# Decoder block: windowed self-attention, masked cross-attention and routed experts, in pairs

A Trainium2 kernel in raw Bass, and a series of changes to it. Each change is traced through the code, then its result is given.

The kernel takes eight sequences as four pairs, and each pair passes a self stage, a cross stage and an experts stage. Every engine has its own instruction stream: `self_stage(0)` first, then a loop of `PAIRS - 1` turns of `cross_stage(i)`, `self_stage(i + 1)` and `experts_stage(i)`, then the last cross and experts stages; gpsimd has `inverse_deviation(0, j)` in the place of a self stage. The sync engine moves data, the tensor engine multiplies into the eight banks of `ps`, the scalar engine takes exponentials and copies, the vector engine does norms, maxima and routing, and gpsimd supplies `rstd`, `v2`, `wu` and `du`. Single buffers such as `x_in`, `xn` and `rstd` are reused for every pair. Semaphores that only rise order all of it, most waits asking for a count worked out from the pair index, with 16 added per DMA.

## The inputs

The reference program's inputs, by name, type and shape:

~~~text
x: float32 [8, 128, 256]
ctx_2048: float32 [8, 128, 256]
mask_Bx1x2048_fk1: float32 [8, 1, 256]
L0_attn_w_qkv: float32 [768, 256]
L0_attn_w_out: float32 [256, 256]
L0_attn_w_c1: float32 [64, 256]
L0_attn_w_c2: float32 [1, 64]
L0_xattn_Wq: float32 [128, 128]
L0_xattn_bq: float32 [128]
L0_xattn_Wk: float32 [128, 128]
L0_xattn_bk: float32 [128]
L0_xattn_Wv: float32 [128, 128]
L0_xattn_bv: float32 [128]
L0_ffn_expert_bias: float32 [8]
L0_ffn_gate_w: float32 [8, 256]
L0_ffn_w1: float32 [8, 128, 256]
L0_ffn_w2: float32 [8, 256, 128]
L0_ffn_w3: float32 [8, 128, 256]
L0_ffn_sw1: float32 [128, 256]
L0_ffn_sw2: float32 [256, 128]
L0_ffn_sw3: float32 [128, 256]
~~~

## The kernel

This version passes the check below. Parts that the changes do not touch are left out, as marked.

~~~python
from contextlib import ExitStack
import concourse.bass as bass
from concourse import mybir
import numpy as np
F32 = mybir.dt.float32
BF16 = mybir.dt.bfloat16
ALU = mybir.AluOpType
ACT = mybir.ActivationFunctionType
AX = mybir.AxisListType
P = 128
B, D = 8, 256
PAIRS = B // 2
H = 16
HD1, HD2 = D // H, P // H
E = 8
KT = D // P
WINDOW = 64
NEG = 1.0e6
MASKED = -1.0e30
EPS = 1e-5
COMBOS = ((0, 1, 2, 0, 1, 0), (0, 0, 0, 1, 1, 2))
MASK_ROW, MASK_ROWS = len(COMBOS[0]) * HD2, 12
MAX_ROW = 96
A_ROWS, B_ROWS = MAX_ROW, MAX_ROW + 3
A0, A1, B0, B1, PV, F0, F1 = 0, 1, 2, 3, 4, 6, 7
ORDER = (E,) + tuple(range(E))
class Chain:
    def __init__(self, engine, sem, links):
        self.engine, self.sem, self.links = engine, sem, links
    def start(self, turn):
        self.base, self.n = turn * self.links, 0
    def link(self, instruction):
        instruction.then_inc(self.sem, 1)
        self.n += 1
        self.engine.wait_ge(self.sem, self.base + self.n)
    def end(self):
        assert self.n == self.links, self.n
def decoder(nc, x, ctx_in, mask, wqkv, wout, wq, wk, wv, bq, bk, bv, ebias, gate, w13, w2,
            cos, sin, keep_qk, keep_kq, ident, lower, out):
    with ExitStack() as stack:
        def sb(name, shape, dt=F32):
            return stack.enter_context(nc.sbuf_tensor(name, shape, dt))
        def sem(name):
            return stack.enter_context(nc.semaphore(name))
        ps = stack.enter_context(nc.psum_tensor("ps", [P, 8, 512], F32))
# ... lines 46 to 133 left out
        d_parts1 = nc.dram_tensor("d_parts1", [3, 2, 2, P, D], BF16).ap()
        d_parts2 = nc.dram_tensor("d_parts2", [2, 3, 2, P, D], BF16).ap()
        d_mT1 = nc.dram_tensor("d_mT1", [3 * H, D], BF16).ap()
        d_mT2 = nc.dram_tensor("d_mT2", [2, 3 * H, D], BF16).ap()
        d_o1 = nc.dram_tensor("d_o1", [H, 32, D], F32).ap()
        d_o2 = nc.dram_tensor("d_o2", [2, H, 16, D], F32).ap()
        d_mrow = nc.dram_tensor("d_mrow", [2, B, MASK_ROWS, D], BF16).ap()
        d_g = nc.dram_tensor("d_g", [E, D], F32).ap()
# ... lines 142 to 146 left out
        mall_ld = sem("mall_ld")
        fills = sem("fills")
        consts = sem("consts")
        mrow_chain = sem("mrow_chain")
# ... lines 151 to 183 left out
        oproj = sem("oproj")
        x1_ready = sem("x1_ready")
        ln2_chain = sem("ln2_chain")
        xn2_ready = sem("xn2_ready")
        mbcs_ready = sem("mbcs_ready")
        proj2 = sem("proj2")
        q2_done = sem("q2_done")
        qk2_done = sem("qk2_done")
        v2t_ready = sem("v2t_ready")
        v2_ready = sem("v2_ready")
        high2 = sem("high2")
        rest2_ready = sem("rest2_ready")
# ... lines 196 to 203 left out
        mT2_ps = sem("mT2_ps")
        mT2_sb = sem("mT2_sb")
        mT2_st = sem("mT2_st")
        mrow2_ld = [sem(f"mrow2_ld{a}") for a in range(2)]
        sb2 = sem("sb2")
        exp2 = sem("exp2")
        pv2g = sem("pv2g")
        o2_sb = sem("o2_sb")
        o2_st = sem("o2_st")
        o2_ld = [sem(f"o2_ld{a}") for a in range(2)]
        x2_chain = sem("x2_chain")
        x2_ready = sem("x2_ready")
        ln3_chain = sem("ln3_chain")
        xn3_ready = sem("xn3_ready")
        xT3_ps = sem("xT3_ps")
        xT3_sb = sem("xT3_sb")
        logits = sem("logits")
# ... lines 221 to 234 left out
        down = sem("down")
        x3_ready = sem("x3_ready")
        out_st = sem("out_st")
        block = stack.enter_context(nc.Block())
        N_STACK1 = 16 * 2 * len(COMBOS[0])
        N_STACK2 = 16 * (2 * len(COMBOS[0]) + 2)
        FIRST, REST = 6, 12
        @block.sync
        def _(sp):
            def load_x(j):
                sp.dma_start(x_in[:], x[bass.ds(2 * j, 2)].rearrange("a s d -> s a d")).then_inc(x_ld, 16)
            def load_ctx(i):
                sp.dma_start(ctx_sb[:], ctx_in[bass.ds(2 * i, 2)].rearrange("a s d -> s a d")).then_inc(ctx_ld, 16)
                sp.dma_start(m_bc[:], mask[bass.ds(2 * i, 2)].rearrange("a o t -> o a t").broadcast_to([P, 2, D])
                             ).then_inc(mbc_ld, 16)
                for a in range(2):
                    sp.dma_start(m_col[:, a, :], mask[bass.ds(2 * i + a, 1)].rearrange("a o (k p) -> p (a o k)", p=P),
                                 allow_slow_non_contiguous=True).then_inc(mbc_ld, 16)
            load_x(0)
            sp.dma_start(id_f[:], ident).then_inc(ld_first, 16)
            sp.dma_start(wqkv_sb[:], wqkv.rearrange("(k p) n -> p k n", p=P)).then_inc(ld_first, 16)
# ... lines 256 to 284 left out
            def self_max(j):
                sp.wait_ge(mT1_sb, j + 1)
                sp.dma_start(d_mT1, mT1[:]).then_inc(mT1_st, 16)
                sp.wait_ge(mT1_st, 16 * (j + 1))
                sp.dma_start(stack1[0][MAX_ROW:B_ROWS].rearrange("c h s -> c (h s)"),
                             d_mT1.rearrange("(c h) s -> c (h s)", h=H)).then_inc(mrow1_ld, 16)
# ... lines 291 to 311 left out
            def cross_mask_rows(i):
                for a in range(2):
                    for n in range(2):
                        rows = d_mrow[n, bass.ds(2 * i + a, 1)].rearrange("a r (o t) -> (a r) o t", o=1)
                        sp.dma_start(stack2[a][n][MASK_ROW:MASK_ROW + MASK_ROWS],
                                     rows.broadcast_to([MASK_ROWS, H, D])).then_inc(stack2_ld[a], 16)
            def cross_max(i, a):
                sp.wait_ge(mT2_sb, 2 * i + a + 1)
                sp.dma_start(d_mT2[a], mT2[:, a, :]).then_inc(mT2_st, 16)
                sp.wait_ge(mT2_st, 16 * (2 * i + a + 1))
                sp.dma_start(stack2[a][0][MAX_ROW:B_ROWS].rearrange("c h t -> c (h t)"),
                             d_mT2[a].rearrange("(c h) t -> c (h t)", h=H)).then_inc(mrow2_ld[a], 16)
            def cross_out(i, a):
                sp.wait_ge(o2_sb, 2 * i + a + 1)
                for q in range(4):
                    sp.dma_start(d_o2[a].rearrange("(g q) r t -> q r g t", q=4)[q],
                                 o2[32 * q:32 * q + 16]).then_inc(o2_st, 16)
                sp.wait_ge(o2_st, 64 * (2 * i + a + 1))
                sp.dma_start(o2d[:, a, :], d_o2[a, :, 0:HD2, :]).then_inc(o2_ld[a], 16)
                sp.dma_start(o2s[:, a, :], d_o2[a, :, HD2:2 * HD2, :]).then_inc(o2_ld[a], 16)
            def self_stage(j):
                self_stacks(j)
                self_max(j)
                self_out(j)
            def cross_stage(i):
                sp.wait_ge(exp2, 32 * i)
                cross_mask_rows(i)
                cross_stacks(i)
                cross_max(i, 0)
                cross_max(i, 1)
                cross_out(i, 0)
                cross_out(i, 1)
            def experts_stage(i):
                sp.wait_ge(gT_sb, i + 1)
                sp.dma_start(d_g, gT[:]).then_inc(gT_st, 16)
                sp.wait_ge(gT_st, 16 * (i + 1))
                sp.dma_start(g_bc[:].rearrange("p e t -> p (e t)"),
                             d_g.rearrange("(o e) t -> o (e t)", o=1).broadcast_to([P, E * D])).then_inc(g_ld, 16)
                sp.wait_ge(x3_ready, i + 1)
                sp.dma_start(out[bass.ds(2 * i, 2)].rearrange("a s d -> s a d"), x3[:]).then_inc(out_st, 16)
            self_stage(0)
            sp.wait_ge(mrow_st, 32)
            with sp.Fori(0, PAIRS - 1) as i:
                sp.wait_ge(x1_ready, i + 1)
                load_x(i + 1)
                cross_stage(i)
                self_stage(i + 1)
                sp.wait_ge(v2_ready, i + 1)
                sp.wait_ge(x2_ready, 2 * i + 2)
                load_ctx(i + 1)
                experts_stage(i)
            cross_stage(PAIRS - 1)
            experts_stage(PAIRS - 1)
            sp.wait_ge(out_st, 16 * PAIRS)
        @block.tensor
        def _(pe):
            def self_project(j):
                pe.wait_ge(xn1_ready, j + 1)
                pe.wait_ge(exp2, 32 * j)
                for k in range(KT):
                    for a in range(2):
                        mm = pe.transpose(ps[:, B0, D * k + P * a:D * k + P * (a + 1)],
                                          xn[:, a, P * k:P * (k + 1)], id_f[:])
                mm.then_inc(xT1_ps, 1)
                pe.wait_ge(xT1_sb, j + 1)
                pe.wait_ge(mT2_sb, 2 * j)
                for n, bank in enumerate((A0, A1, B0, B1)):
                    for t in range(2):
                        for k in range(KT):
                            mm = pe.matmul(ps[:, bank, D * t:D * (t + 1)],
                                           wqkv_sb[:, k, D * n + P * t:D * n + P * (t + 1)], xn1T[:, k, :],
                                           start=(k == 0), stop=(k == KT - 1))
                    mm.then_inc(proj1, 1)
                pe.wait_ge(o2_sb, 2 * j)
                for a in range(2):
                    for k in range(KT):
                        mm = pe.matmul(ps[:, PV, D * a:D * (a + 1)], xn1T[:, k, P * a:P * (a + 1)],
                                       wqkv_sb[:, k, 4 * D:5 * D], start=(k == 0), stop=(k == KT - 1))
                mm.then_inc(proj1, 1)
            def self_scores(j):
                pe.wait_ge(stack1_ld, N_STACK1 * (j + 1))
                for c in range(8):
                    a, h0 = c // 4, 4 * (c % 4)
                    if c < 2:
                        pe.wait_ge(rope_read, 4 * j + 2)
                    else:
                        pe.wait_ge(max1_done, 8 * j + c - 1)
                    bank = ps[:, A0 + c % 2, :]
# ... lines 400 to 412 left out
            def self_values(j):
                pe.wait_ge(mrow1_ld, 16 * (j + 1))
                pe.wait_ge(rope_read, 4 * j + 4)
                pe.wait_ge(v1_ready, j + 1)
                def scores(c):
                    a, h0 = c % 2, 4 * (c // 2)
                    if c >= 2:
                        pe.wait_ge(exp1, 8 * j + c - 1)
                    bank = ps[:, B0 + c % 2, :]
                    pe.matmul(bank, id_b[:], keep_sb[:, 1].rearrange("p g s -> p (g s)"), start=True, stop=False,
                              skip_group_check=True)
                    for n in range(4):
                        cols = slice(P * a, P * (a + 1))
                        mm = pe.matmul(bank[:, P * n:P * (n + 1)], stack1[1][0:B_ROWS, h0 + n, cols],
                                       stack1[0][0:B_ROWS, h0 + n, cols], start=False, stop=(n == 3),
                                       skip_group_check=True)
                    mm.then_inc(sb1, 1)
                def values(c):
                    a, g = c % 2, c // 2
                    pe.wait_ge(exp1, 8 * j + c + 1)
                    for n in range(4):
                        at = D * (g % 2) + P * a
                        mm = pe.matmul(ps[32 * n:32 * n + 32, PV + g // 2, at:at + P], v1[:, a, 4 * g + n, :],
                                       prob1[:, c % 4, P * n:P * (n + 1)], start=True, stop=True)
                    mm.then_inc(pv1, 1)
                scores(0)
                for c in range(8):
                    if c < 7:
                        scores(c + 1)
                    values(c)
            def self_project_out(j):
                pe.wait_ge(attn_ready, j + 1)
                pe.wait_ge(mT1_sb, j + 1)
                for a in range(2):
                    for k in range(KT):
                        mm = pe.matmul(ps[:, A0, D * a:D * (a + 1)], attnT[:, k, P * a:P * (a + 1)],
                                       wout_sb[:, k, :], start=(k == 0), stop=(k == KT - 1))
                mm.then_inc(oproj, 1)
            def cross_project(i):
                pe.wait_ge(xn2_ready, i + 1)
                pe.wait_ge(ctx_ld, 16 * (i + 1))
                pe.wait_ge(x1_ready, i + 1)
                pe.wait_ge(exp1, 8 * (i + 1))
                for a in range(2):
                    pe.matmul(ps[:, A0 + a, 0:D], wx_sb[:, 0, :], xn[:, a, :], start=True, stop=True)
                    pe.matmul(ps[:, A0 + a, D:2 * D], wx_sb[:, 1, :], ctx_sb[:, a, :],
                              start=True, stop=True).then_inc(proj2, 1)
                for n in range(4):
                    mm = pe.matmul(ps[:, B0, P * n:P * (n + 1)], ctx_sb[:, n // 2, P * (n % 2):P * (n % 2 + 1)],
                                   wx_sb[:, 2, :], start=True, stop=True)
                mm.then_inc(proj2, 1)
            def cross_max_scores(i, a, chunks):
                for c in chunks:
# ... lines 466 to 486 left out
            def cross_exp_scores(i, a, g):
# ... lines 488 to 491 left out
                for h in range(4 * g, 4 * g + 4):
                    u = 16 * a + h
                    if u >= 2:
                        pe.wait_ge(exp2, 32 * i + u - 1)
                    for t in range(2):
                        mm = pe.matmul(ps[:, B0 + h % 2, D * t:D * (t + 1)],
# ... lines 498 to 500 left out
            def cross_values(i, a, g):
                pe.wait_ge(exp2, 32 * i + 16 * a + 4 * g + 4)
                if g == 0:
                    pe.wait_ge(v2_ready, i + 1)
                    if a == 0:
                        pe.wait_ge(mT2_sb, 2 * i + 1)
                    else:
                        pe.wait_ge(o2_sb, 2 * i + 1)
                for t in range(2):
                    for n in range(4):
                        h = 4 * g + n
                        mm = pe.matmul(ps[32 * n:32 * n + 32, PV + g // 2, D * (g % 2):D * (g % 2 + 1)],
                                       v2[:, 2 * a + t, h, :], prob2[:, h % 8, D * t:D * (t + 1)],
                                       start=(t == 0), stop=(t == 1))
                mm.then_inc(pv2g, 1)
            def experts_prepare(i):
                pe.wait_ge(xn3_ready, i + 1)
                for k in range(KT):
                    for a in range(2):
                        mm = pe.transpose(ps[:, F0, D * k + P * a:D * k + P * (a + 1)],
                                          xn[:, a, P * k:P * (k + 1)], id_f[:])
                mm.then_inc(xT3_ps, 1)
                pe.wait_ge(xT3_sb, i + 1)
                pe.wait_ge(x3_ready, i)
                for a in range(2):
                    for k in range(KT):
                        mm = pe.matmul(ps[:, F1, E * a:E * (a + 1)], xn3T[:, k, P * a:P * (a + 1)], gate_sb[:, k, :],
                                       start=(k == 0), stop=(k == KT - 1))
                mm.then_inc(logits, 1)
            def expert_up(i, n):
                e, u = ORDER[n], 9 * i + n
                if n > 0:
                    pe.wait_ge(u_ready, u)
                for w in range(2):
                    for k in range(KT):
                        mm = pe.matmul(ps[:, F0, D * w:D * (w + 1)], w13_sb[:, e, k, w, :], xn3T[:, k, :],
                                       start=(k == 0), stop=(k == KT - 1))
                mm.then_inc(up, 1)
# ... lines 539 to 552 left out
            def self_stage(j):
                self_project(j)
                self_scores(j)
                self_values(j)
                self_project_out(j)
            def cross_stage(i):
                cross_project(i)
                cross_max_scores(i, 0, range(16))
                cross_max_scores(i, 1, range(4))
                cross_turn_max(i, 0)
                cross_max_scores(i, 1, range(4, 14))
                cross_exp_scores(i, 0, 0)
                cross_max_scores(i, 1, range(14, 16))
                cross_exp_scores(i, 0, 1)
                cross_values(i, 0, 0)
                cross_turn_max(i, 1)
                for g in (1, 2):
                    cross_exp_scores(i, 0, g + 1)
                    cross_values(i, 0, g)
                cross_values(i, 0, 3)
                for g in range(4):
                    cross_exp_scores(i, 1, g)
                    if g:
                        cross_values(i, 1, g - 1)
                cross_values(i, 1, 3)
            def experts_stage(i):
                experts_prepare(i)
                expert_up(i, 0)
                experts_turn_gates(i)
                for n in range(1, E + 1):
                    expert_up(i, n)
                    expert_down(i, n - 1)
                expert_down(i, E)
            pe.wait_ge(ld_first, 16 * FIRST)
            pe.wait_ge(consts, 2)
            pe.wait_ge(fills, 15)
            self_project(0)
            self_scores(0)
            self_values(0)
            pe.wait_ge(ld_rest, 16 * REST)
            self_project_out(0)
            with pe.Fori(0, PAIRS - 1) as i:
                cross_stage(i)
                self_stage(i + 1)
                experts_stage(i)
            cross_stage(PAIRS - 1)
            experts_stage(PAIRS - 1)
        @block.scalar
        def _(act):
            def self_stage(j):
                act.wait_ge(xT1_ps, j + 1)
                act.copy(xn1T[:].rearrange("p k s -> p (k s)"), ps[:, B0, :]).then_inc(xT1_sb, 1)
                act.wait_ge(proj1, 5 * j + 5)
                act.copy(v1[:, :, :, 0:HD1], ps[:, PV, :].rearrange("p (a h d) -> p a h d", a=2, h=H)
                         ).then_inc(v1_ready, 1)
                act.wait_ge(rope_done, 2 * j + 2)
                act.copy(parts1[:, 0], qk1[:]).then_inc(high1, 1)
                act.wait_ge(rest1_ready, j + 1)
                act.copy(parts1[:, 1], rest1[:]).then_inc(mid1, 1)
                act.wait_ge(mT1_ps, j + 1)
                act.copy(mT1[:], ps[0:3 * H, A0, :].bitcast(BF16)[:, 0:D]).then_inc(mT1_sb, 1)
                for c in range(8):
                    act.wait_ge(sb1, 8 * j + c + 1)
                    if c >= 4:
                        act.wait_ge(pv1, 8 * j + c - 3)
                    act.activation(prob1[:, c % 4, :], ps[:, B0 + c % 2, :], ACT.Exp,
                                   scale=float(HD1) ** -0.5).then_inc(exp1, 1)
                act.wait_ge(pv1, 8 * (j + 1))
                act.wait_ge(o2_st, 128 * j)
                act.copy(o1[:].rearrange("p g s -> p (g s)"), ps[:, PV:PV + 2, :].rearrange("p b n -> p (b n)")
                         ).then_inc(o1_sb, 1)
            def turn_max(i, a):
                act.wait_ge(mT2_ps, 2 * i + a + 1)
                act.copy(mT2[:, a, :], ps[0:3 * H, (PV, A0)[a], :].bitcast(BF16)[:, 0:D]).then_inc(mT2_sb, 1)
            def exponentials(i, a, heads):
                for h in heads:
                    u = 16 * a + h
                    act.wait_ge(sb2, 32 * i + u + 1)
                    if u < 8:
                        act.wait_ge(pv2g, 8 * i)
                    elif h % 4 == 0:
                        act.wait_ge(pv2g, 8 * i + u // 4 - 1)
                    act.activation(prob2[:, h % 8, :], ps[:, B0 + h % 2, :], ACT.Exp).then_inc(exp2, 1)
            def cross_out(i, a):
                act.wait_ge(pv2g, 8 * i + 4 * a + 4)
                act.wait_ge(o1_st, 64 * (i + 1))
                act.wait_ge(o2_st, 64 * (2 * i + a))
                act.copy(o2[:].rearrange("p g s -> p (g s)"), ps[:, PV:PV + 2, :].rearrange("p b n -> p (b n)")
                         ).then_inc(o2_sb, 1)
            def cross_stage(i):
                act.wait_ge(qk2_done, 2 * i + 2)
                for a in range(2):
                    ins = act.copy(parts2[:, a, 0], qk2[:, a])
                ins.then_inc(high2, 1)
                act.wait_ge(rest2_ready, i + 1)
                for a in range(2):
                    ins = act.copy(parts2[:, a, 1], rest2[:, a])
                ins.then_inc(mid2, 1)
                turn_max(i, 0)
                exponentials(i, 0, range(8))
                turn_max(i, 1)
                exponentials(i, 0, range(8, 16))
                cross_out(i, 0)
                exponentials(i, 1, range(16))
                cross_out(i, 1)
            def experts_stage(i):
                act.wait_ge(xT3_ps, i + 1)
                act.copy(xn3T[:].rearrange("p k s -> p (k s)"), ps[:, F0, :]).then_inc(xT3_sb, 1)
                act.wait_ge(logits, i + 1)
                act.activation(ez[:].rearrange("p a e -> p (a e)"), ps[:, F1, 0:2 * E], ACT.Exp, scale=-1.0
                               ).then_inc(ez_ready, 1)
                def exp_up(n):
                    act.wait_ge(u_ready, 9 * i + n + 1)
                    if n >= 2:
                        act.wait_ge(du_ready, 9 * i + n - 1)
                    act.activation(eu[:, n % 2, :], u13[:, n % 2, 0, :], ACT.Exp, scale=-1.0).then_inc(eu_ready, 1)
                exp_up(0)
                act.wait_ge(gT_ps, i + 1)
                act.copy(gT[:], ps[0:E, F1, 0:D]).then_inc(gT_sb, 1)
                for n in range(1, E + 1):
                    exp_up(n)
            self_stage(0)
            with act.Fori(0, PAIRS - 1) as i:
                cross_stage(i)
                self_stage(i + 1)
                experts_stage(i)
            cross_stage(PAIRS - 1)
            experts_stage(PAIRS - 1)
        @block.gpsimd
        def _(pool):
            for n in range(2):
                nc.gpsimd.memset(stack1[n][:], 0.0).then_inc(fills, 1)
            for a in range(2):
                for n in range(2):
                    nc.gpsimd.memset(stack2[a][n][:], 0.0).then_inc(fills, 1)
            nc.gpsimd.memset(v1[:], 1.0).then_inc(fills, 1)
            nc.gpsimd.memset(v2[:], 1.0).then_inc(fills, 1)
            nc.gpsimd.memset(minus_half[:], -0.5).then_inc(fills, 1)
            nc.gpsimd.memset(mparts1[:], 0.0).then_inc(fills, 1)
            nc.gpsimd.memset(mparts2[:], 0.0).then_inc(fills, 1)
            nc.gpsimd.memset(one[:], 1.0).then_inc(fills, 1)
            pool.wait_ge(fills, 12)
            nc.gpsimd.memset(stack1[1][MAX_ROW:P], 1.0).then_inc(fills, 1)
            for a in range(2):
                nc.gpsimd.memset(stack2[a][1][MAX_ROW:P], 1.0).then_inc(fills, 1)
            def inverse_deviation(which, turn):
                pool.wait_ge(var_ready[which], turn + 1)
                nc.gpsimd.tensor_tensor(rstd[:], var_eps[:], minus_half[:], ALU.pow).then_inc(rstd_ready[which], 1)
            def cross_stage(i):
                inverse_deviation(1, i)
                pool.wait_ge(v2t_ready, i + 1)
                pool.wait_ge(mbc_ld, 48 * (i + 1))
                pool.wait_ge(pv2g, 8 * i)
                for n in range(4):
                    keep = m_col[:, n // 2, n % 2:n % 2 + 1].rearrange("p (o u) -> p o u", o=1)
                    ins = nc.gpsimd.tensor_tensor(v2[:, n, :, 0:HD2], v2t[:, n, :].rearrange("p (h d) -> p h d", h=H),
                                                  keep.broadcast_to([P, H, HD2]), ALU.mult)
                ins.then_inc(v2_ready, 1)
            def experts_stage(i):
                inverse_deviation(2, i)
                for n in range(E + 1):
                    u = 9 * i + n
                    pool.wait_ge(u_ready, u + 1)
                    if n >= 2:
                        pool.wait_ge(h_ready, u - 1)
                    nc.gpsimd.tensor_tensor(wu[:, n % 2, :], u13[:, n % 2, 0, :], u13[:, n % 2, 1, :], ALU.mult
                                            ).then_inc(wu_ready, 1)
                    pool.wait_ge(eu_ready, u + 1)
                    nc.gpsimd.tensor_tensor(du[:, n % 2, :], eu[:, n % 2, :], one[:].broadcast_to([P, D]), ALU.add
                                            ).then_inc(du_ready, 1)
            pool.wait_ge(fills, 15)
            inverse_deviation(0, 0)
            with pool.Fori(0, PAIRS - 1) as i:
                cross_stage(i)
                inverse_deviation(0, i + 1)
                experts_stage(i)
            cross_stage(PAIRS - 1)
            experts_stage(PAIRS - 1)
        @block.vector
        def _(dve):
            v = nc.vector
            dve.wait_ge(ld_first, 16 * FIRST)
            v.tensor_copy(id_b[:], id_f[:]).then_inc(consts, 1)
            v.tensor_copy(keep_sb[:], keep_f[:].rearrange("p n (o s) -> p n o s", o=1).broadcast_to([P, 2, 4, P])
                          ).then_inc(consts, 1)
            ln = [Chain(dve, s, 2) for s in (ln1_chain, ln2_chain, ln3_chain)]
            def layer_norm(which, turn, src, ready):
                chain = ln[which]
                chain.start(turn)
                for a in range(2):
                    ins = v.bn_stats(stats[:, a, :], src[:, a, :])
                chain.link(ins)
                v.memset(settled[:], 0.0)
                for a in range(2):
                    ins = v.bn_aggr(moments[:, a, :], stats[:, a, :])
                chain.link(ins)
                v.tensor_scalar(var_eps[:], moments[:, :, 1:2], EPS, None, ALU.add).then_inc(var_ready[which], 1)
                dve.wait_ge(rstd_ready[which], turn + 1)
                for a in range(2):
                    ins = v.tensor_scalar(xn[:, a, :], src[:, a, :], moments[:, a, 0:1], rstd[:, a, :],
                                          ALU.subtract, ALU.mult)
                ins.then_inc(ready, 1)
                chain.end()
            mrow = Chain(dve, mrow_chain, 11)
            def mask_rows():
                mrow.start(0)
                dve.wait_ge(mall_ld, 16)
                v.memset(mrow_k[:, 0:3, :], 1.0)
                mrow.link(v.tensor_scalar(m_pen[:], m_all[:], -1.0, 1.0, ALU.mult, ALU.add))
                mrow.link(v.tensor_scalar(m_pen[:], m_pen[:], -NEG, None, ALU.mult))
                for n, src in enumerate((m_pen, m_all)):
                    part = [mrow_q[:, 3 * n + c, :] for c in range(3)]
                    mrow.link(v.tensor_copy(part[0], src[:]))
                    mrow.link(v.tensor_tensor(m_r[:, n, :], src[:], part[0], ALU.subtract))
                    mrow.link(v.tensor_copy(part[1], m_r[:, n, :]))
                    if n == 0:
                        mrow.link(v.tensor_tensor(part[2], m_r[:, n, :], part[1], ALU.subtract))
                v.tensor_tensor(mrow_q[:, 5, :], m_r[:, 1, :], mrow_q[:, 4, :], ALU.subtract).then_inc(mrow_chain, 1)
                mrow.n += 1
                dve.wait_ge(mrow_chain, mrow.n)
                for r in (2, 3):
                    v.tensor_copy(mrow_q[:, 3 * r:3 * r + 3, :], mrow_q[:, 3:6, :])
                for c in range(3):
                    src = mrow_q[:, c:c + 1, :]
                    ins = v.tensor_copy(mrow_k[:, 3 + 3 * c:6 + 3 * c, :], src.broadcast_to([B, 3, D]))
                assert mrow.n == 10
                ins.then_inc(mrow_chain, 1)
            mp1 = Chain(dve, mp1_chain, 3)
            mp2 = Chain(dve, mp2_chain, 3)
            def max_parts(chain, turn, top, rest, parts, ready):
                parts = parts[:, :, 0:3 * H].rearrange("p t (c h) -> p t c h", c=3)
                chain.start(turn)
                chain.link(v.tensor_scalar(parts[:, :, 0, :], top, -1.0, None, ALU.mult))
                chain.link(v.scalar_tensor_tensor(rest, top, -1.0, parts[:, :, 0, :], ALU.mult, ALU.subtract))
                chain.link(v.tensor_copy(parts[:, :, 1, :], rest))
                v.tensor_tensor(parts[:, :, 2, :], rest, parts[:, :, 1, :], ALU.subtract).then_inc(ready, 1)
                chain.end()
            def self_stage(j):
                dve.wait_ge(x_ld, 16 * (j + 1))
                dve.wait_ge(proj2, 3 * j)
                layer_norm(0, j, x_in, xn1_ready)
                dve.wait_ge(pv2g, 8 * j)
                for n in range(2):
                    for m, table in enumerate((cos_sb, sin_sb)):
                        dve.wait_ge(proj1, 5 * j + 2 * n + m + 1)
                        v.tensor_tensor(rope_t[:, n, m, :].rearrange("p (g s) -> p g s", g=4),
                                        ps[:, A0 + 2 * n + m, :].rearrange("p (g s) -> p g s", g=4),
                                        table[:].rearrange("p (o s) -> p o s", o=1).broadcast_to([P, 4, P]), ALU.mult
                                        ).then_inc(rope_read, 1)
                    dve.wait_ge(rope_read, 4 * j + 2 * n + 2)
                    v.tensor_tensor(qk1[:, n, :], rope_t[:, n, 0, :], rope_t[:, n, 1, :], ALU.add
                                    ).then_inc(rope_done, 1)
                dve.wait_ge(high1, j + 1)
                dve.wait_ge(rope_done, 2 * j + 2)
                v.tensor_tensor(rest1[:], qk1[:], parts1[:, 0], ALU.subtract).then_inc(rest1_ready, 1)
                dve.wait_ge(mid1, j + 1)
                dve.wait_ge(rest1_ready, j + 1)
                v.tensor_tensor(parts1[:, 2], rest1[:], parts1[:, 1], ALU.subtract).then_inc(parts1_ready, 1)
                for c in range(8):
                    a, h0 = c // 4, 4 * (c % 4)
                    dve.wait_ge(sa1, 8 * j + c + 1)
                    v.tensor_reduce(max1[:, a, h0:h0 + 4], ps[:, A0 + c % 2, :].rearrange("p (g s) -> p g s", g=4),
                                    AX.X, ALU.max).then_inc(max1_done, 1)
                dve.wait_ge(max1_done, 8 * (j + 1))
                max_parts(mp1, j, max1[:], mrest1[:], mparts1, mparts1_ready)
                dve.wait_ge(o1_ld, 64 * (j + 1))
                v.reciprocal(o1s[:], o1s[:]).then_inc(o1_inverse, 1)
                dve.wait_ge(o1_inverse, j + 1)
                v.tensor_tensor(attnT[:], o1d[:], o1s[:], ALU.mult).then_inc(attn_ready, 1)
                dve.wait_ge(oproj, j + 1)
                v.tensor_tensor(x1[:].rearrange("p a d -> p (a d)"), ps[:, A0, :],
                                x_in[:].rearrange("p a d -> p (a d)"), ALU.add).then_inc(x1_ready, 1)
            x2c = Chain(dve, x2_chain, 3)
            def cross_project(i):
                dve.wait_ge(x1_ready, i + 1)
                dve.wait_ge(xT1_ps, i + 1)
                dve.wait_ge(xT3_ps, i)
                layer_norm(1, i, x1, xn2_ready)
                dve.wait_ge(mbc_ld, 48 * (i + 1))
                v.tensor_scalar(m_bcs[:], m_bc[:], float(HD2) ** -0.5, None, ALU.mult).then_inc(mbcs_ready, 1)
                dve.wait_ge(mbcs_ready, i + 1)
                for a in range(2):
                    dve.wait_ge(proj2, 3 * i + a + 1)
                    v.scalar_tensor_tensor(qk2[:, a, 0, :], ps[:, A0 + a, 0:D], bqk_sb[:, 0:1], m_bcs[:, a, :],
                                           ALU.add, ALU.mult)
                    v.scalar_tensor_tensor(qk2[:, a, 1, :], ps[:, A0 + a, D:2 * D], bqk_sb[:, 1:2], m_bc[:, a, :],
                                           ALU.add, ALU.mult).then_inc(qk2_done, 1)
                dve.wait_ge(proj2, 3 * i + 3)
                dve.wait_ge(v2_ready, i)
                v.tensor_tensor(v2t[:], ps[:, B0, :].rearrange("p (n c) -> p n c", n=4),
                                bv_sb[:].rearrange("p (o c) -> p o c", o=1).broadcast_to([P, 4, P]), ALU.add
                                ).then_inc(v2t_ready, 1)
                dve.wait_ge(high2, i + 1)
                for a in range(2):
                    ins = v.tensor_tensor(rest2[:, a], qk2[:, a], parts2[:, a, 0], ALU.subtract)
                ins.then_inc(rest2_ready, 1)
                dve.wait_ge(mid2, i + 1)
                dve.wait_ge(rest2_ready, i + 1)
                for a in range(2):
                    ins = v.tensor_tensor(parts2[:, a, 2], rest2[:, a], parts2[:, a, 1], ALU.subtract)
                ins.then_inc(parts2_ready, 1)
            def cross_max(i, a):
                for c in range(16):
                    dve.wait_ge(sa2, 32 * i + 16 * a + c + 1)
                    v.tensor_reduce(max2[:, a, c // 8, 2 * (c % 8):2 * (c % 8) + 2],
                                    ps[:, A0 + c % 2, :].rearrange("p (g s) -> p g s", g=2), AX.X, ALU.max
                                    ).then_inc(max2_done, 1)
                dve.wait_ge(max2_done, 32 * i + 16 * a + 16)
                max_parts(mp2, 2 * i + a, max2[:, a], mrest2[:, a], mparts2[:, a], mparts2_ready)
            def cross_out(i, a):
# ... lines 863 to 868 left out
                x2c.end()
            def cross_stage(i):
                cross_project(i)
                cross_max(i, 0)
                cross_max(i, 1)
                cross_out(i, 0)
                cross_out(i, 1)
            route = Chain(dve, route_chain, 7)
            def experts_stage(i, ready1):
                dve.wait_ge(x2_ready, 2 * i + 2)
                dve.wait_ge(proj2, 3 * (i + 1))
                dve.wait_ge(xT1_ps, ready1)
                layer_norm(2, i, x2, xn3_ready)
                def read_up(n):
                    dve.wait_ge(up, 9 * i + n + 1)
                    if n >= 2:
                        dve.wait_ge(eu_ready, 9 * i + n - 1)
                        dve.wait_ge(wu_ready, 9 * i + n - 1)
                    src = ps[:, F0, :].rearrange("p (w t) -> p w t", w=2)
                    if ORDER[n] == E:
                        ins = v.tensor_copy(u13[:, n % 2], src)
                    else:
                        ins = v.tensor_tensor(u13[:, n % 2], src,
                                              g_bc[:, ORDER[n]:ORDER[n] + 1, :].broadcast_to([P, 2, D]), ALU.mult)
                    ins.then_inc(u_ready, 1)
                def hidden(n):
                    dve.wait_ge(du_ready, 9 * i + n + 1)
                    dve.wait_ge(wu_ready, 9 * i + n + 1)
                    if n >= 2:
                        dve.wait_ge(down, 9 * i + n - 1)
                    v.reciprocal(ru[:, n % 2, :], du[:, n % 2, :]).then_inc(ru_ready, 1)
                    dve.wait_ge(ru_ready, 9 * i + n + 1)
                    v.tensor_tensor(hT[:, n % 2, :], wu[:, n % 2, :], ru[:, n % 2, :], ALU.mult).then_inc(h_ready, 1)
                dve.wait_ge(ez_ready, i + 1)
                route.start(i)
                route.link(v.tensor_scalar(den[:], ez[:], 1.0, None, ALU.add))
                route.link(v.reciprocal(score[:], den[:]))
                route.link(v.tensor_tensor(biased[:], score[:],
                                           ebias_sb[:].rearrange("p (o e) -> p o e", o=1).broadcast_to([P, 2, E]),
                                           ALU.add))
                other = biased[:].rearrange("p a (o f) -> p a o f", o=1).broadcast_to([P, 2, E, E])
                own = biased[:].rearrange("p a (e o) -> p a e o", o=1).broadcast_to([P, 2, E, E])
                v.tensor_tensor(above[:], other, own, ALU.is_gt)
                route.link(v.tensor_tensor(equal[:], other, own, ALU.is_equal))
                route.link(v.tensor_tensor(equal[:], equal[:],
                                           lower_sb[:].rearrange("p (o e) f -> p o e f", o=1)
                                           .broadcast_to([P, 2, E, E]), ALU.mult))
                route.link(v.tensor_tensor(above[:], above[:], equal[:], ALU.add))
                route.link(v.tensor_reduce(rank[:], above[:], AX.X, ALU.add))
                v.scalar_tensor_tensor(gates[:], rank[:], 2.0, score[:], ALU.is_lt, ALU.mult
                                       ).then_inc(gates_ready, 1)
                route.end()
                read_up(0)
                dve.wait_ge(g_ld, 16 * (i + 1))
                for n in range(1, E + 1):
                    read_up(n)
                    hidden(n - 1)
                hidden(E)
                dve.wait_ge(down, 9 * (i + 1))
                dve.wait_ge(out_st, 16 * i)
                v.tensor_tensor(x3[:].rearrange("p a d -> p (a d)"), ps[:, F1, :],
                                x2[:].rearrange("p a d -> p (a d)"), ALU.add).then_inc(x3_ready, 1)
            mask_rows()
            dve.wait_ge(fills, 12)
            self_stage(0)
            dve.wait_ge(ld_rest, 16 * REST)
            with dve.Fori(0, PAIRS - 1) as i:
                cross_stage(i)
                self_stage(i + 1)
                experts_stage(i, i + 2)
            cross_stage(PAIRS - 1)
            experts_stage(PAIRS - 1, PAIRS)
def _tables():
    inv = 1.0 / 10000.0 ** (np.arange(0, HD1, 2, dtype=np.float32) / HD1)
    angle = np.outer(inv, np.arange(P, dtype=np.float32)).astype(np.float32)
    sign = np.where(np.arange(HD1 // 2) % 2 == 0, -1.0, 1.0)[:, None]
    cos = np.repeat(np.cos(angle), H, axis=0).astype(np.float32)
    sin = np.repeat(np.sin(angle) * sign, H, axis=0).astype(np.float32)
    q, k = np.arange(P)[:, None], np.arange(P)[None, :]
    keep = np.where((q - k >= 0) & (q - k < WINDOW), 0.0, MASKED).astype(np.float32)
    lower = (np.arange(E)[None, :] < np.arange(E)[:, None]).astype(np.float32).reshape(1, E * E)
    return cos, sin, keep, np.ascontiguousarray(keep.T), np.eye(P, dtype=np.float32), lower
def kernel(**inputs):
    import concourse.bacc as _bacc
    from concourse.bass_utils import run_bass_kernel_spmd as _run
    get = {k: np.asarray(v) for k, v in inputs.items()}
    depth, head = np.arange(HD1)[:, None], np.arange(H)[None, :]
# ... lines 956 to 975 left out
    for name, a in arrays.items():
        a = np.ascontiguousarray(a)
        feed[f"in_{name}"] = a
        args.append(nc.dram_tensor(f"in_{name}", a.shape, mybir.dt.from_np(a.dtype), kind="ExternalInput").ap())
    args.append(nc.dram_tensor("out_0", (B, P, D), F32, kind="ExternalOutput").ap())
# ... lines 981 to 984 left out
~~~

## The check

Each version is built for the chip and then run in the instruction-level simulator with its race detector on. The run must end, and the outputs must be finite and agree with the reference within bounds. A version can fail by a data race (a PSUM bank conflict among them), a semaphore race, a deadlock, NaN or inf, wrong values, a read of memory that it has not written, or a refusal by the build. The simulator fills memory that was never written with NaN and refuses most reads of bytes that still belong to an earlier tile.

## Change 1, to the kernel above

~~~diff
--- before.py
+++ after.py
@@ -350,10 +350,10 @@
                 sp.wait_ge(x3_ready, i + 1)
                 sp.dma_start(out[bass.ds(2 * i, 2)].rearrange("a s d -> s a d"), x3[:]).then_inc(out_st, 16)
             self_stage(0)
+            sp.wait_ge(x1_ready, 1)
+            load_x(1)
             sp.wait_ge(mrow_st, 32)
             with sp.Fori(0, PAIRS - 1) as i:
-                sp.wait_ge(x1_ready, i + 1)
-                load_x(i + 1)
                 cross_stage(i)
                 self_stage(i + 1)
                 sp.wait_ge(v2_ready, i + 1)
~~~

The change takes `load_x(i + 1)` and its `x1_ready` wait out of the sync engine's loop and issues `load_x(1)` once, after `self_stage(0)`. Two things are to be checked: whether `x_ld` reaches the `16 * (j + 1)` that the vector engine awaits in every `self_stage(j)`, and whether each load into `x_in` starts only after `x1` has been computed from the pair held there.

Each `load_x` adds 16 to `x_ld`. The calls are now `load_x(0)` at the start and `load_x(1)` before the loop, 32 in all. The vector engine's `dve.wait_ge(x_ld, 16 * (j + 1))` asks for 16 in `self_stage(0)`, 32 in `self_stage(1)` on turn 0, and 48 in `self_stage(2)` on turn 1. The count stays 16 short.

`load_x(1)` stands behind `sp.wait_ge(x1_ready, 1)`. That increment sits on the add that reads `x_in` into `x1`, the last read of pair 0, so this overwrite is ordered.

On turn 1 the vector engine stops before its third norm of `x_in`. `var_ready[0]` stays at 2, so gpsimd stops in `inverse_deviation(0, 2)`. `xn1_ready` stays at 2, so the tensor engine stops in `self_project(2)`. `xT1_ps` stays at 2, so the scalar engine stops in `self_stage(2)` and never brings `mT1_sb` to 3. Sync cannot pass `self_stacks(2)`, and it has no further `x` load to issue anyway. All five engines stay parked.

Verdict: it deadlocks.

Result: the version deadlocked.

~~~text
DeadlockException: Deadlock detected!
simulate(): machine quiescent with 8 timeline(s) still parked — deadlock:
  The program has branches, so an instruction said to be still to come may never run.
  Core 0: DVE is stuck at I-2568 (RegisterAlu, just before kernel.py:743): x_ld (Sem102) is 32 and must be >= 48. Everything found on this core that adds to it has run; SP I-109 (DMACopy, kernel.py:245) is the last in program order.
  Core 0: PL is stuck at I-2108 (TensorTensor, kernel.py:700): var_ready0 (Sem110) is 2 and must be >= 3. DVE I-2583 (TensorScalarPtr, kernel.py:749) adds 1 on each pass of its loop, and DVE is stuck in that loop at I-2568.
[cut]
~~~

## Change 2, to the kernel above

~~~diff
--- before.py
+++ after.py
@@ -24,6 +24,9 @@
 A_ROWS, B_ROWS = MAX_ROW, MAX_ROW + 3
 A0, A1, B0, B1, PV, F0, F1 = 0, 1, 2, 3, 4, 6, 7
 ORDER = (E,) + tuple(range(E))
+def wait(engine, sem, count):
+    if not (isinstance(count, int) and count == 0):
+        engine.wait_ge(sem, count)
 class Chain:
     def __init__(self, engine, sem, links):
         self.engine, self.sem, self.links = engine, sem, links
@@ -334,7 +337,7 @@
                 self_max(j)
                 self_out(j)
             def cross_stage(i):
-                sp.wait_ge(exp2, 32 * i)
+                wait(sp, exp2, 32 * i)
                 cross_mask_rows(i)
                 cross_stacks(i)
                 cross_max(i, 0)
@@ -351,7 +354,7 @@
                 sp.dma_start(out[bass.ds(2 * i, 2)].rearrange("a s d -> s a d"), x3[:]).then_inc(out_st, 16)
             self_stage(0)
             sp.wait_ge(mrow_st, 32)
-            with sp.Fori(0, PAIRS - 1) as i:
+            def turn(i):
                 sp.wait_ge(x1_ready, i + 1)
                 load_x(i + 1)
                 cross_stage(i)
@@ -360,6 +363,9 @@
                 sp.wait_ge(x2_ready, 2 * i + 2)
                 load_ctx(i + 1)
                 experts_stage(i)
+            turn(0)
+            with sp.Fori(1, PAIRS - 1) as i:
+                turn(i)
             cross_stage(PAIRS - 1)
             experts_stage(PAIRS - 1)
             sp.wait_ge(out_st, 16 * PAIRS)
@@ -367,14 +373,14 @@
         def _(pe):
             def self_project(j):
                 pe.wait_ge(xn1_ready, j + 1)
-                pe.wait_ge(exp2, 32 * j)
+                wait(pe, exp2, 32 * j)
                 for k in range(KT):
                     for a in range(2):
                         mm = pe.transpose(ps[:, B0, D * k + P * a:D * k + P * (a + 1)],
                                           xn[:, a, P * k:P * (k + 1)], id_f[:])
                 mm.then_inc(xT1_ps, 1)
                 pe.wait_ge(xT1_sb, j + 1)
-                pe.wait_ge(mT2_sb, 2 * j)
+                wait(pe, mT2_sb, 2 * j)
                 for n, bank in enumerate((A0, A1, B0, B1)):
                     for t in range(2):
                         for k in range(KT):
@@ -382,7 +388,7 @@
                                            wqkv_sb[:, k, D * n + P * t:D * n + P * (t + 1)], xn1T[:, k, :],
                                            start=(k == 0), stop=(k == KT - 1))
                     mm.then_inc(proj1, 1)
-                pe.wait_ge(o2_sb, 2 * j)
+                wait(pe, o2_sb, 2 * j)
                 for a in range(2):
                     for k in range(KT):
                         mm = pe.matmul(ps[:, PV, D * a:D * (a + 1)], xn1T[:, k, P * a:P * (a + 1)],
@@ -521,7 +527,7 @@
                                           xn[:, a, P * k:P * (k + 1)], id_f[:])
                 mm.then_inc(xT3_ps, 1)
                 pe.wait_ge(xT3_sb, i + 1)
-                pe.wait_ge(x3_ready, i)
+                wait(pe, x3_ready, i)
                 for a in range(2):
                     for k in range(KT):
                         mm = pe.matmul(ps[:, F1, E * a:E * (a + 1)], xn3T[:, k, P * a:P * (a + 1)], gate_sb[:, k, :],
@@ -636,7 +642,7 @@
             def cross_out(i, a):
                 act.wait_ge(pv2g, 8 * i + 4 * a + 4)
                 act.wait_ge(o1_st, 64 * (i + 1))
-                act.wait_ge(o2_st, 64 * (2 * i + a))
+                wait(act, o2_st, 64 * (2 * i + a))
                 act.copy(o2[:].rearrange("p g s -> p (g s)"), ps[:, PV:PV + 2, :].rearrange("p b n -> p (b n)")
                          ).then_inc(o2_sb, 1)
             def cross_stage(i):
@@ -672,7 +678,10 @@
                 for n in range(1, E + 1):
                     exp_up(n)
             self_stage(0)
-            with act.Fori(0, PAIRS - 1) as i:
+            cross_stage(0)
+            self_stage(1)
+            experts_stage(0)
+            with act.Fori(1, PAIRS - 1) as i:
                 cross_stage(i)
                 self_stage(i + 1)
                 experts_stage(i)
@@ -838,7 +847,7 @@
                     v.scalar_tensor_tensor(qk2[:, a, 1, :], ps[:, A0 + a, D:2 * D], bqk_sb[:, 1:2], m_bc[:, a, :],
                                            ALU.add, ALU.mult).then_inc(qk2_done, 1)
                 dve.wait_ge(proj2, 3 * i + 3)
-                dve.wait_ge(v2_ready, i)
+                wait(dve, v2_ready, i)
                 v.tensor_tensor(v2t[:], ps[:, B0, :].rearrange("p (n c) -> p n c", n=4),
                                 bv_sb[:].rearrange("p (o c) -> p o c", o=1).broadcast_to([P, 4, P]), ALU.add
                                 ).then_inc(v2t_ready, 1)
@@ -925,14 +934,17 @@
                     hidden(n - 1)
                 hidden(E)
                 dve.wait_ge(down, 9 * (i + 1))
-                dve.wait_ge(out_st, 16 * i)
+                wait(dve, out_st, 16 * i)
                 v.tensor_tensor(x3[:].rearrange("p a d -> p (a d)"), ps[:, F1, :],
                                 x2[:].rearrange("p a d -> p (a d)"), ALU.add).then_inc(x3_ready, 1)
             mask_rows()
             dve.wait_ge(fills, 12)
             self_stage(0)
             dve.wait_ge(ld_rest, 16 * REST)
-            with dve.Fori(0, PAIRS - 1) as i:
+            cross_stage(0)
+            self_stage(1)
+            experts_stage(0, 2)
+            with dve.Fori(1, PAIRS - 1) as i:
                 cross_stage(i)
                 self_stage(i + 1)
                 experts_stage(i, i + 2)
~~~

The change peels turn 0 out of the sync, scalar and vector loops, leaves the tensor and gpsimd loops whole, and routes several waits through a helper that drops a literal zero count. Two things are to be checked: whether each peeled engine still runs turns 0 to `PAIRS - 1` once each in the old order, and whether `wait` drops only waits that hold at the start.

Sync calls `turn(0)`, its loop runs turns 1 and 2, and `cross_stage(3)` and `experts_stage(3)` follow. With `self_stage(0)` in front and `self_stage(i + 1)` in each turn, self stages 0 to 3 occur once. Scalar and vector write out `cross_stage(0)`, `self_stage(1)`, `experts_stage(0)` and then take the same two trips. Vector's `ready1` is 2, then 3 and 4, then `PAIRS`, which is 4. A semaphore counts executed increments, so `exp2` still gains 32 per cross stage and `x1_ready` 1 per self stage, which is what the rolled tensor loop counts on, and `u_ready` 9 per experts stage, which the rolled gpsimd loop counts on.

`wait` skips only when `isinstance(count, int) and count == 0`. These semaphores start at 0 and are only raised, so such a wait holds at once. In the peeled turn `64 * (2 * i + a)` is 0 for `a` = 0 and dropped, but 64 for `a` = 1 and kept. In these loops the `Fori` variable is a run-time value whose body is emitted once, so counts built on it are no Python int: tensor's `x3_ready, i` is still emitted. The last calls pass literal 3, giving nonzero counts.

Verdict: it passes the check.

Result: the version passed the check.

## Change 3, to the kernel above

~~~diff
--- before.py
+++ after.py
@@ -350,15 +350,17 @@
                 sp.wait_ge(x3_ready, i + 1)
                 sp.dma_start(out[bass.ds(2 * i, 2)].rearrange("a s d -> s a d"), x3[:]).then_inc(out_st, 16)
             self_stage(0)
+            sp.wait_ge(x1_ready, 1)
+            load_x(1)
             sp.wait_ge(mrow_st, 32)
             with sp.Fori(0, PAIRS - 1) as i:
-                sp.wait_ge(x1_ready, i + 1)
-                load_x(i + 1)
                 cross_stage(i)
                 self_stage(i + 1)
                 sp.wait_ge(v2_ready, i + 1)
                 sp.wait_ge(x2_ready, 2 * i + 2)
                 load_ctx(i + 1)
+                sp.wait_ge(x1_ready, i + 2)
+                load_x(1 + i)
                 experts_stage(i)
             cross_stage(PAIRS - 1)
             experts_stage(PAIRS - 1)
~~~

The change issues `load_x(1)` before the sync loop and moves the in-loop load behind `load_ctx(i + 1)`, as `load_x(1 + i)` after a wait for `x1_ready` at `i + 2`. Two things are to be checked: whether `x_in` is overwritten only after `self_stage(i + 1)` has last read it, and whether `x_in` holds pair `j` when the vector engine runs `self_stage(j)`.

The vector engine reads `x_in` in `layer_norm(0, j, x_in, xn1_ready)` and last in the add that forms `x1` and increments `x1_ready`. The load in turn `i` stands behind `sp.wait_ge(x1_ready, i + 2)`, the increment made by `self_stage(i + 1)`. No overwrite comes before that stage's last read.

The loads now run in the order `load_x(0)`, `load_x(1)`, then `load_x(1 + i)` for `i` = 0, 1, 2. The pairs fetched are 0, 1, 1, 2, 3, and `x_ld` reaches 16, 32, 48, 64, 80. `self_stage(j)` waits only for `16 * (j + 1)`. `self_stage(0)` and `self_stage(1)` get pairs 0 and 1. `self_stage(2)` is released at 48 by the second fetch of pair 1, and `self_stage(3)` at 64 by the fetch of pair 2. Pair 3 arrives as the fifth load, which no vector stage awaits.

Every wait is met, so the run ends. `experts_stage` still stores to `out[bass.ds(2 * i, 2)]`, so sequences 4 and 5 are computed from pair 1's `x`, and sequences 6 and 7 from pair 2's. Those four outputs are wrong.

Verdict: it gives wrong values.

Result: the version gave wrong values.

~~~text
output 0 (8, 128, 256): relative error 1.004e+00 (under 2e-2 is asked for); farthest at (6, 92, 206): -33.400516510009766 for 32.05082321166992
~~~

## Change 4, on top of change 2

~~~diff
--- before.py
+++ after.py
@@ -711,7 +711,7 @@
                 inverse_deviation(1, i)
                 pool.wait_ge(v2t_ready, i + 1)
                 pool.wait_ge(mbc_ld, 48 * (i + 1))
-                pool.wait_ge(pv2g, 8 * i)
+                wait(pool, pv2g, 8 * i)
                 for n in range(4):
                     keep = m_col[:, n // 2, n % 2:n % 2 + 1].rearrange("p (o u) -> p o u", o=1)
                     ins = nc.gpsimd.tensor_tensor(v2[:, n, :, 0:HD2], v2t[:, n, :].rearrange("p (h d) -> p h d", h=H),
@@ -731,7 +731,10 @@
                                             ).then_inc(du_ready, 1)
             pool.wait_ge(fills, 15)
             inverse_deviation(0, 0)
-            with pool.Fori(0, PAIRS - 1) as i:
+            cross_stage(0)
+            inverse_deviation(0, 1)
+            experts_stage(0)
+            with pool.Fori(1, PAIRS - 1) as i:
                 cross_stage(i)
                 inverse_deviation(0, i + 1)
                 experts_stage(i)
@@ -798,9 +801,9 @@
                 chain.end()
             def self_stage(j):
                 dve.wait_ge(x_ld, 16 * (j + 1))
-                dve.wait_ge(proj2, 3 * j)
+                wait(dve, proj2, 3 * j)
                 layer_norm(0, j, x_in, xn1_ready)
-                dve.wait_ge(pv2g, 8 * j)
+                wait(dve, pv2g, 8 * j)
                 for n in range(2):
                     for m, table in enumerate((cos_sb, sin_sb)):
                         dve.wait_ge(proj1, 5 * j + 2 * n + m + 1)
@@ -835,7 +838,7 @@
             def cross_project(i):
                 dve.wait_ge(x1_ready, i + 1)
                 dve.wait_ge(xT1_ps, i + 1)
-                dve.wait_ge(xT3_ps, i)
+                wait(dve, xT3_ps, i)
                 layer_norm(1, i, x1, xn2_ready)
                 dve.wait_ge(mbc_ld, 48 * (i + 1))
                 v.tensor_scalar(m_bcs[:], m_bc[:], float(HD2) ** -0.5, None, ALU.mult).then_inc(mbcs_ready, 1)
~~~

The change peels turn 0 out of the gpsimd loop and passes four more waits, on `pv2g`, `proj2` and `xT3_ps`, through `wait`. Two things are to be checked: whether gpsimd still produces `rstd`, `v2`, `wu` and `du` in the order and with the counts its consumers await, and whether every `wait` call with a loop-variable count still emits its wait.

Gpsimd now runs `inverse_deviation(0, 0)`, then `cross_stage(0)`, `inverse_deviation(0, 1)`, `experts_stage(0)`, two trips with `i` = 1 and 2, then `cross_stage(3)` and `experts_stage(3)`. Each of the three `rstd_ready` semaphores rises by 1 per norm, `v2_ready` by 1 per cross stage, `wu_ready` and `du_ready` by 9 per experts stage, 36 in total. Vector awaits `turn + 1` on `rstd_ready[which]` and `9 * i + n + 1` on the other two; tensor awaits `v2_ready` at `i + 1`. Vector's norms come as 0, 1, 0, 2 from the start, the order in which gpsimd fills the one `rstd`.

On gpsimd, `8 * i` is a literal 0 only in `cross_stage(0)`, before `v2` has any reader. The trips emit 8 and 16 and the last call 24, matching 8 `pv2g` increments per cross stage. Vector drops the three waits changed here only in `self_stage(0)` and `cross_project(0)`. Later calls emit 3, 6, 9 on `proj2`, 8, 16, 24 on `pv2g` and 1, 2, 3 on `xT3_ps`; inside this `Fori` the count is no Python int. So `xn` and `v2` keep their guards.

Verdict: it passes the check.

Result: the version passed the check.

## Change 5, on top of change 4

~~~diff
--- before.py
+++ after.py
@@ -597,7 +597,10 @@
             self_values(0)
             pe.wait_ge(ld_rest, 16 * REST)
             self_project_out(0)
-            with pe.Fori(0, PAIRS - 1) as i:
+            cross_stage(0)
+            self_stage(1)
+            experts_stage(0)
+            with pe.Fori(1, PAIRS - 1) as i:
                 cross_stage(i)
                 self_stage(i + 1)
                 experts_stage(i)
@@ -624,7 +627,7 @@
                     act.activation(prob1[:, c % 4, :], ps[:, B0 + c % 2, :], ACT.Exp,
                                    scale=float(HD1) ** -0.5).then_inc(exp1, 1)
                 act.wait_ge(pv1, 8 * (j + 1))
-                act.wait_ge(o2_st, 128 * j)
+                wait(act, o2_st, 128 * j)
                 act.copy(o1[:].rearrange("p g s -> p (g s)"), ps[:, PV:PV + 2, :].rearrange("p b n -> p (b n)")
                          ).then_inc(o1_sb, 1)
             def turn_max(i, a):
@@ -635,7 +638,7 @@
                     u = 16 * a + h
                     act.wait_ge(sb2, 32 * i + u + 1)
                     if u < 8:
-                        act.wait_ge(pv2g, 8 * i)
+                        wait(act, pv2g, 8 * i)
                     elif h % 4 == 0:
                         act.wait_ge(pv2g, 8 * i + u // 4 - 1)
                     act.activation(prob2[:, h % 8, :], ps[:, B0 + h % 2, :], ACT.Exp).then_inc(exp2, 1)
~~~

The change peels turn 0 out of the tensor engine's loop and passes the scalar engine's `o2_st` wait in `self_stage` and `pv2g` wait in `exponentials` through `wait`. Two things are to be checked: whether the tensor engine's peeled turn and shortened loop keep the old order and semaphore counts, and whether `o1` and `prob2` stay guarded against overwriting on every turn after the first.

After `self_project_out(0)` the tensor engine runs `cross_stage(0)`, `self_stage(1)`, `experts_stage(0)`, then trips `i` = 1 and 2, then `cross_stage(3)` and `experts_stage(3)`. Each self stage still adds 5 to `proj1` and 8 to `pv1`; each cross stage adds 3 to `proj2` and 8 to `pv2g`. In the peeled `self_stage(1)` the `wait` counts are 32 on `exp2`, 2 on `mT2_sb` and 2 on `o2_sb`, all emitted. `experts_prepare(0)` drops `x3_ready` at 0, when no `x3` add has yet read bank `F1`.

For `o1`, sync's `cross_out` issues 4 stores of 16 for each `a`, so `o2_st` gains 128 per pair. `128 * j` is dropped for `j` = 0 and emitted as 128, 256, 384. Scalar has also passed `act.wait_ge(o1_st, 64 * (i + 1))` in `cross_out(i, 0)` before it reaches `self_stage(i + 1)`.

For `prob2`, eight slots are reused. At `u < 8` the count `8 * i` covers all eight `cross_values` of the previous pair; it is dropped only for pair 0, which has no earlier `cross_values`, and emitted as 8, 16, 24. From `u` = 8 on, the first of each four heads keeps its plain wait.

Verdict: it passes the check.

Result: the version passed the check.

## Change 6, on top of change 4

~~~diff
--- before.py
+++ after.py
@@ -597,7 +597,10 @@
             self_values(0)
             pe.wait_ge(ld_rest, 16 * REST)
             self_project_out(0)
-            with pe.Fori(0, PAIRS - 1) as i:
+            cross_stage(0)
+            self_stage(1)
+            experts_stage(0)
+            with pe.Fori(1, PAIRS - 1) as i:
                 cross_stage(i)
                 self_stage(i + 1)
                 experts_stage(i)
@@ -624,7 +627,7 @@
                     act.activation(prob1[:, c % 4, :], ps[:, B0 + c % 2, :], ACT.Exp,
                                    scale=float(HD1) ** -0.5).then_inc(exp1, 1)
                 act.wait_ge(pv1, 8 * (j + 1))
-                act.wait_ge(o2_st, 128 * j)
+                wait(act, o2_st, 128 * j)
                 act.copy(o1[:].rearrange("p g s -> p (g s)"), ps[:, PV:PV + 2, :].rearrange("p b n -> p (b n)")
                          ).then_inc(o1_sb, 1)
             def turn_max(i, a):
@@ -635,7 +638,7 @@
                     u = 16 * a + h
                     act.wait_ge(sb2, 32 * i + u + 1)
                     if u < 8:
-                        act.wait_ge(pv2g, 8 * i)
+                        wait(act, pv2g, 8 * i)
                     elif h % 4 == 0:
                         act.wait_ge(pv2g, 8 * i + u // 4 - 1)
                     act.activation(prob2[:, h % 8, :], ps[:, B0 + h % 2, :], ACT.Exp).then_inc(exp2, 1)
@@ -850,7 +853,7 @@
                     v.scalar_tensor_tensor(qk2[:, a, 1, :], ps[:, A0 + a, D:2 * D], bqk_sb[:, 1:2], m_bc[:, a, :],
                                            ALU.add, ALU.mult).then_inc(qk2_done, 1)
                 dve.wait_ge(proj2, 3 * i + 3)
-                wait(dve, v2_ready, i)
+                dve.wait_ge(v2_ready, i)
                 v.tensor_tensor(v2t[:], ps[:, B0, :].rearrange("p (n c) -> p n c", n=4),
                                 bv_sb[:].rearrange("p (o c) -> p o c", o=1).broadcast_to([P, 4, P]), ALU.add
                                 ).then_inc(v2t_ready, 1)
@@ -937,17 +940,14 @@
                     hidden(n - 1)
                 hidden(E)
                 dve.wait_ge(down, 9 * (i + 1))
-                wait(dve, out_st, 16 * i)
+                dve.wait_ge(out_st, 16 * i)
                 v.tensor_tensor(x3[:].rearrange("p a d -> p (a d)"), ps[:, F1, :],
                                 x2[:].rearrange("p a d -> p (a d)"), ALU.add).then_inc(x3_ready, 1)
             mask_rows()
             dve.wait_ge(fills, 12)
             self_stage(0)
             dve.wait_ge(ld_rest, 16 * REST)
-            cross_stage(0)
-            self_stage(1)
-            experts_stage(0, 2)
-            with dve.Fori(1, PAIRS - 1) as i:
+            with dve.Fori(0, PAIRS - 1) as i:
                 cross_stage(i)
                 self_stage(i + 1)
                 experts_stage(i, i + 2)
~~~

The change peels turn 0 out of the tensor engine's loop, moves two scalar-engine waits to `wait`, and restores the vector engine's loop from 0 with plain waits on `v2_ready` and `out_st`. Two things are to be checked: whether the rolled vector loop and the peeled engines agree on semaphore counts every turn, and whether the `wait` calls left in vector code still guard their buffers.

Vector's loop takes `i` = 0, 1, 2 and is followed by `cross_stage(3)` and `experts_stage(3)`, so its stages run as cross 0, self 1, experts 0 and onward. Tensor writes out turn 0, takes trips 1 and 2, and ends on the same two calls. Increments count executions, whether unrolled or looped. Tensor's `self_project(i + 1)` brings `xT1_ps` to `i + 2`, which is the `ready1` that `experts_stage(i, i + 2)` awaits. Vector's nine `read_up` calls bring `u_ready` to `9 * i + 9`; `expert_up` awaits `9 * i + n`, and scalar and gpsimd await `9 * i + n + 1`. A `Chain` takes `base = turn * links` from the loop variable in the same way.

Three `wait` calls stay in vector code. `proj2` and `pv2g` lose only `self_stage(0)`; with `j` = `i + 1` they ask for 3, 6, 9 and 8, 16, 24. `xT3_ps, i` is built on a `Fori` variable, so it is emitted and asks 0, 1, 2, then a literal 3. The plain `v2_ready` and `out_st` waits ask 0 on the first trip, and after that guard `v2t` and `x3`. Scalar's two new `wait` calls drop the count for pair 0 alone, before which there is no store from `o2` and no `cross_values`.

Verdict: it passes the check.

Result: the version passed the check.
